# Second expert layer: double-buffered PSUM outputs for consecutive tiles and an earlier start for layer2

A Trainium2 kernel in raw Bass, reviewed for correctness before it was run.

## The reference

~~~python
import numpy as np
import jax
import jax.numpy as jnp
def _softmax(x, axis=-1):
    return jax.nn.softmax(x, axis=axis)
def _gelu(x):
    return jax.nn.gelu(x, approximate=True)
def _silu(x):
    return jax.nn.silu(x)
def _sigmoid(x):
    return jax.nn.sigmoid(x)
def _layernorm(x, axis=-1, eps=1e-05):
    m = jnp.mean(x, axis=axis, keepdims=True)
    v = jnp.var(x, axis=axis, keepdims=True)
    return (x - m) / jnp.sqrt(v + eps)
def _scatter_add(tgt, idx, src, axis=0):
    return tgt.at[idx].add(src)
def _segment_sum(src, seg, n):
    return jax.ops.segment_sum(src, seg, n)
kernel_name = 'mk_adaln_d1_jaxref_r8_be4a76'
def setup_inputs(seed: int=0):
    np.random.seed(seed)
    _w = jnp.asarray
    def _L0_attn_setup():
        import jax, jax.numpy as jnp
        import numpy as np
        def _prefix_scan_causal(x, a):
            def combine(c1, c2):
                a1, x1 = c1
                a2, x2 = c2
                return (a2 * a1, a2 * x1 + x2)
            _, h = jax.lax.associative_scan(combine, (a, x), axis=1)
            return h
        key = jax.random.key(seed)
        ks = jax.random.split(key, 4)
        B, S, D = (8, 512, 128)
        scale = 1.0 / np.sqrt(D)
        x = jax.random.normal(ks[0], (B, S, D), dtype=jnp.float32)
        Wg = jax.random.normal(ks[1], (D, D), dtype=jnp.float32) * scale
        Wv = jax.random.normal(ks[2], (D, D), dtype=jnp.float32) * scale
        Wd = jax.random.normal(ks[3], (D, D), dtype=jnp.float32) * scale
        bg = jnp.zeros((D,), jnp.float32)
        bv = jnp.zeros((D,), jnp.float32)
        bd = jnp.full((D,), 1.0, jnp.float32)
        return {'x': x, 'Wg': Wg, 'bg': bg, 'Wv': Wv, 'bv': bv, 'Wd': Wd, 'bd': bd}
    _L0_attn_in = _L0_attn_setup()
    def _L0_ffn_setup():
        import jax, jax.numpy as jnp
        import numpy as np
        D, H, O, E, TOPK = (128, 512, 128, 8, 2)
        B, L = (2, 256)
        ROUTE_SCALE = 1.0
        key = jax.random.key(seed)
        ks = jax.random.split(key, 7)
        gb = float(np.sqrt(6.0 / (E + D)))
        return {'x': jax.random.normal(ks[0], (B, L, D), dtype=jnp.float32), 'gate_w': jax.random.uniform(ks[1], (E, D), jnp.float32, -gb, gb), 'gate_b': jnp.zeros((E,), jnp.float32), 'w1': jax.random.normal(ks[2], (E, D, H), jnp.float32) * 0.02, 'b1': jnp.zeros((E, H), jnp.float32), 'w2': jax.random.normal(ks[3], (E, H, O), jnp.float32) * 0.02, 'b2': jnp.zeros((E, O), jnp.float32)}
    _L0_ffn_in = _L0_ffn_setup()
    _L0_c = _w((lambda *s: np.random.randn(*s).astype(np.float32) * 0.05)(32, 128))
    _L0_wmod = _w((lambda *s: np.random.randn(*s).astype(np.float32) * 0.05)(128, 6 * 128) * 128 ** (-0.5))
    _d = {'L0_attn_x': _L0_attn_in['x'], 'L0_attn_Wg': _L0_attn_in['Wg'], 'L0_attn_bg': _L0_attn_in['bg'], 'L0_attn_Wv': _L0_attn_in['Wv'], 'L0_attn_bv': _L0_attn_in['bv'], 'L0_attn_Wd': _L0_attn_in['Wd'], 'L0_attn_bd': _L0_attn_in['bd'], 'L0_ffn_gate_w': _L0_ffn_in['gate_w'], 'L0_ffn_gate_b': _L0_ffn_in['gate_b'], 'L0_ffn_w1': _L0_ffn_in['w1'], 'L0_ffn_b1': _L0_ffn_in['b1'], 'L0_ffn_w2': _L0_ffn_in['w2'], 'L0_ffn_b2': _L0_ffn_in['b2'], 'L0_c': _L0_c, 'L0_wmod': _L0_wmod}
    _x0 = _d['L0_attn_x']
    _d['L0_attn_x'] = jax.random.normal(jax.random.fold_in(jax.random.key(seed), 1), (32, 256, 128), dtype=_x0.dtype)
    del _x0
    return _d
def reference(L0_attn_x, L0_attn_Wg, L0_attn_bg, L0_attn_Wv, L0_attn_bv, L0_attn_Wd, L0_attn_bd, L0_ffn_gate_w, L0_ffn_gate_b, L0_ffn_w1, L0_ffn_b1, L0_ffn_w2, L0_ffn_b2, L0_c, L0_wmod):
    def _L0_attn_ref(x, Wg, bg, Wv, bv, Wd, bd):
        import jax, jax.numpy as jnp
        import numpy as np
        def _prefix_scan_causal(x, a):
            def combine(c1, c2):
                a1, x1 = c1
                a2, x2 = c2
                return (a2 * a1, a2 * x1 + x2)
            _, h = jax.lax.associative_scan(combine, (a, x), axis=1)
            return h
        g = jax.nn.sigmoid(jnp.einsum('bsd,ed->bse', x, Wg) + bg)
        a = jax.nn.sigmoid(jnp.einsum('bsd,ed->bse', x, Wd) + bd)
        v = jnp.einsum('bsd,ed->bse', x, Wv) + bv
        h = _prefix_scan_causal((1.0 - a) * v, a)
        return h * g
    def _L0_ffn_ref(x, gate_w, gate_b, w1, b1, w2, b2):
        import jax, jax.numpy as jnp
        import numpy as np
        D, H, O, E, TOPK = (128, 512, 128, 8, 2)
        B, L = (2, 256)
        ROUTE_SCALE = 1.0
        Bb, Ll, Dd = x.shape
        N = Bb * Ll
        x_flat = x.reshape(N, Dd)
        logits = x_flat @ gate_w.T + gate_b
        probs = jax.nn.softmax(logits * ROUTE_SCALE, axis=-1)
        topk_vals, topk_idx = jax.lax.top_k(probs, TOPK)
        dense_gate = jnp.zeros((N, E), probs.dtype).at[jnp.arange(N)[:, None], topk_idx].set(topk_vals)
        h = jax.nn.relu(jnp.einsum('nd,edh->neh', x_flat, w1) + b1)
        y = jnp.einsum('neh,eho->neo', h, w2) + b2
        out_flat = jnp.einsum('ne,neo->no', dense_gate, y)
        return out_flat.reshape(Bb, Ll, O)
    x = L0_attn_x
    mod = (_silu(L0_c) @ L0_wmod).reshape(L0_c.shape[0], 6, 1, -1)
    sa, ca, ga, sb, cb, gb = (mod[:, 0], mod[:, 1], mod[:, 2], mod[:, 3], mod[:, 4], mod[:, 5])
    ga = (2 * (ga >= 0) - 1) * jnp.maximum(jnp.abs(ga), 0.25)
    gb = (2 * (gb >= 0) - 1) * jnp.maximum(jnp.abs(gb), 0.25)
    h = _layernorm(x, axis=-1) * (1 + ca) + sa
    x = x + ga * _L0_attn_ref(h, L0_attn_Wg, L0_attn_bg, L0_attn_Wv, L0_attn_bv, L0_attn_Wd, L0_attn_bd)
    h = _layernorm(x, axis=-1) * (1 + cb) + sb
    x = x + gb * _L0_ffn_ref(h, L0_ffn_gate_w, L0_ffn_gate_b, L0_ffn_w1, L0_ffn_b1, L0_ffn_w2, L0_ffn_b2)
    return x
_drawn_inputs = setup_inputs
def setup_inputs(seed=0):
    import zlib
    import numpy as np
    out = dict(_drawn_inputs(seed))
    spreads = {'L0_attn_bg': (0.0, 0.8),
     'L0_attn_bv': (0.0, 0.632),
     'L0_attn_bd': (1.0, 0.6),
     'L0_ffn_gate_b': (0.0, 0.8),
     'L0_ffn_b1': (0.0, 0.8),
     'L0_ffn_b2': (0.0, 0.612)}
    factors = {'L0_ffn_gate_w': 3.684, 'L0_ffn_w1': 6.886, 'L0_ffn_w2': 5.409}
    for name, (base, spread) in spreads.items():
        noise = np.random.default_rng([zlib.crc32(name.encode()), seed]).standard_normal(out[name].shape)
        drawn = base * np.exp(spread * noise) if base else spread * noise
        out[name] = jnp.asarray(drawn.astype(out[name].dtype))
    for name, factor in factors.items():
        out[name] = (out[name] * factor).astype(out[name].dtype)
    return out
~~~

## The kernel before

This version passed the check below.

Parts that the change does not touch are left out, as marked.

~~~python
from contextlib import ExitStack
from itertools import chain
import concourse.bass as bass
from concourse import mybir
ALU = mybir.AluOpType
ACT = mybir.ActivationFunctionType
F32 = mybir.dt.float32
F16 = mybir.dt.float16
BF16 = mybir.dt.bfloat16
I32 = mybir.dt.int32
AX_X = mybir.AxisListType.X
P = 128
B, S, D = 32, 256, 128
H, E = 512, 8
HC = H // P
TOK = B * S
NT = TOK // P
GT = 4
GW = GT * P
GB = GW // S
NG = NT // GT
SGS = (3, 3, 2, 2, 2, 2, 2)
NSG = len(SGS)
FIRST = [sum(SGS[:s]) for s in range(NSG)]
LAST = [sum(SGS[:s + 1]) - 1 for s in range(NSG)]
SGT = max(SGS) * GT
RING = 10
X_CHUNKS = ((0,), (1,), (2, 3), (4, 5), (6, 7, 8, 9), (10, 11, 12, 13), (14, 15))
AHEAD = 6
BATCHES = ((-1, (0,), ()), (-1, (1, 2, 3), ()), (0, (4, 5), ())) + tuple(
    (g + 1, tuple(f for f in (g + AHEAD, g + AHEAD + 1) if f < NG), (g, g + 1)) for g in range(0, NG - 4, 2)) + tuple(
    (g, (), (g,)) for g in range(NG - 4, NG))
QUICK = (0, 1) + tuple(range(len(BATCHES) - 2, len(BATCHES)))
CHOOSE_IN = {6: 0, 9: 1, 11: 2, 13: 3, 14: 4}
PLACE_IN = {7: 0, 10: 1, 12: 2, 14: 3, 15: 4}
SCATTER_IN = {7: ((), (0,)), 8: ((1, 2), ()), 10: ((3, 4), ()), 11: ((), (5,)), 12: ((6,), (7,)), 14: ((8, 9), ()),
# ... lines 37 to 39 left out
XN_ACT = 0
WP = 512
PAIRS = E * (E - 1) // 2
TW = 2 * P
HALVES = TW // P
SPAN = TOK + TW
ROWS = (PAIRS // 2 + 1) * SPAN
PAD_J = 3
MID = (PAIRS - 1) / 2
# ... lines 49 to 53 left out
ROW = 3 * D + 4
NOTOK = 1 << 20
BUFS = 2
MIN_TURNS = TOK // TW // BUFS
MAX_TURNS = -(-(TOK // TW + PAIRS) // BUFS)
PEEL = MIN_TURNS - 1
EPS = 1e-5
ROOT = 0x5f3759df - (1 << 30) - (1 << 22)
NEG = -1e30
def adaln_moe_kernel(nc, x, Wg, bg, Wv, bv, Wd, bd, gate_w, gate_b, w1, b1, w2, b2, c, wmod, out):
    x_t = x.rearrange("b (u p) d -> p (b u) d", p=P)
    out_t = out.rearrange("b (u p) d -> p (b u) d", p=P)
    sorted_rows = nc.dram_tensor("sorted_rows", (ROWS, ROW), F32).ap()
    mod_rows = nc.dram_tensor("mod_rows", (B, D), F32).ap()
    out_rows = out.rearrange("b s d -> (b s) d")
    with ExitStack() as ctx:
        def sb(name, shape, dt=F32):
            return ctx.enter_context(nc.sbuf_tensor(name, shape, dt))
        def sem(name):
            return ctx.enter_context(nc.semaphore(name))
        bank = [ctx.enter_context(nc.psum_tensor(f"bank{i}", [P, 512], F32)) for i in range(8)]
# ... lines 75 to 118 left out
        NS = 2 * NT + 2 * AHEAD * GT
        st = sb("st", [P, NS, 6])
        rstd, nmr = sb("rstd", [P, NS]), sb("nmr", [P, NS])
        NV = 4 * GT
# ... lines 123 to 134 left out
        L = sb("L", [P, SGT, E + 1])
# ... lines 136 to 149 left out
        OH = [sb(f"OH{k}", [P, SGT, PAIRS], BF16) for k in range(2)]
# ... lines 151 to 178 left out
        over = sb("over", [P, 1])
        row_mid = sb("row_mid", [P, HALVES, P])
        drop = sb("drop", [P, HALVES, P])
        kept = sb("kept", [P, HALVES, P])
        midx = [sb(f"midx{k}", [P, HALVES], I32) for k in range(BUFS)]
        full = sb("full", [P, 1])
        padt = sb("padt", [P, ROW])
        xs_late = xs[:, NT // 2:NT, :].rearrange("p t d -> p (t d)")
        HW = HC * TW
        TD = HALVES * D
        YW = ROW - D
        def halves(t):
            return t.rearrange("p (t d) -> p t d", t=HALVES)
        hf = [w1f[:, e * HW:(e + 1) * HW].rearrange("p (c t) -> p c t", c=HC) for e in range(2)]
        hh = [[w1f[:, 2 * HW + (2 * k + e) * HW // 2:2 * HW + (2 * k + e + 1) * HW // 2].bitcast(F16).rearrange(
            "p (c t) -> p c t", c=HC) for e in range(2)] for k in range(2)]
        hl = [[w2f[:, (2 * k + e) * HW // 2:(2 * k + e + 1) * HW // 2].bitcast(F16).rearrange(
            "p (c t) -> p c t", c=HC) for e in range(2)] for k in range(2)]
        yin = [halves(xs_late[:, k * HALVES * YW:(k + 1) * HALVES * YW]) for k in range(BUFS)]
        xin = [halves(xs_late[:, 2 * HALVES * YW + k * TD:2 * HALVES * YW + (k + 1) * TD])
               for k in range(BUFS)]
        xh, xl = ([sb(f"{n}{k}", [P, TW], F16) for k in range(2)] for n in ("xh", "xl"))
        ylo, ymix, ygb, yout = ([halves(t[k][:, 0:TD]) for k in range(BUFS)] for t in (xn, hT, a, tg))
        csb_in, wmod_in, w_in, b_in = sem("csb_in"), sem("wmod_in"), sem("w_in"), sem("b_in")
        route_in, b2_in = sem("route_in"), sem("b2_in")
# ... lines 204 to 231 left out
        yps_ready, ylo_ready, yout_ready = sem("yps_ready"), sem("ylo_ready"), sem("yout_ready")
        midx_ready, ymix_ready, ygb_ready = sem('midx_ready'), sem("ymix_ready"), sem("ygb_ready")
        written = [sem(f"written{k}") for k in range(BUFS)]
        pool_turn, dve_turn, sp_turn = sem("pool_turn"), sem("dve_turn"), sem("sp_turn")
        PE_CSILU, PE_W, PE_MODA, PE_MOD, PE_GB, PE_ROUTE = range(1, 7)
# ... lines 237 to 246 left out
                               slice((g - FIRST[sg]) * GT, (stop - FIRST[sg]) * GT)))
                g = stop
            return pieces
        def uses(g):
            return g // RING
        def xrow(t):
            return xs[:, t, :]
        def x1row(t):
            return pay[:, slot(t // GT) * GT + t % GT, X10:X10 + D]
        def after(eng, signal, count):
            if not (isinstance(count, int) and count <= 0):
                eng.wait_ge(signal, count)
        def sg_of(g):
            return [f <= g <= l for f, l in zip(FIRST, LAST)].index(True)
        def batch_cols(x, n):
            _, first, second = BATCHES[n]
            if not second:
                return x[:, first[0] * GT:(first[-1] + 1) * GT]
            if not first:
                return x[:, NT + second[0] * GT:NT + (second[-1] + 1) * GT]
            return batch_pairs(x[:, first[0] * GT:first[0] * GT + 2 * (NT - AHEAD * GT)])
        def batch_pairs(x):
            if len(x.shape) == 3:
                return x.rearrange("p (b t) s -> p b t s", b=2)[:, :, 0:2 * GT, :]
            return x.rearrange("p (b t) -> p b t", b=2)[:, :, 0:2 * GT]
        def batch_part(x, n):
            _, first, second = BATCHES[n]
            x = x[:, 0:(len(first) + len(second)) * GT]
            return x.rearrange("p (b t) -> p b t", b=2) if first and second else x
        def scaled(eng, n):
            if n in QUICK:
                eng.wait_ge(quick_scales, QUICK.index(n) + 1)
            else:
                eng.wait_ge(slow_scales, sum(k not in QUICK for k in range(n + 1)))
        def scaled1(eng, g):
            scaled(eng, [g in first for _, first, _ in BATCHES].index(True))
        def scaled2(eng, g):
            scaled(eng, [g in second for _, _, second in BATCHES].index(True))
        OTHER = (NG - 4, NG - 2)
        def h2_bank(g):
            return bank[0] if g in OTHER else bank[5]
        def h2_tile(g):
            return hT[0] if g in OTHER else h2T
        def logit_bank(sg):
            return bank[6] if sg < NSG - 1 else bank[1]
        def loop_turns(eng):
            return eng.value_load(table[3:4, 0:1], min_val=MIN_TURNS, max_val=MAX_TURNS)
        def last_turn(eng):
            return eng.value_load(table[3:4, 1:2], min_val=MIN_TURNS - 1, max_val=MAX_TURNS - 1)
        def experts(eng, code):
            return [code % E, code // E]
        block = ctx.enter_context(nc.Block())
        @block.sync
        def _(sp):
            def load_x_chunk(c):
                t0, t1 = X_CHUNKS[c][0] * GT, (X_CHUNKS[c][-1] + 1) * GT
                sp.dma_start(xs[:, t0:t1, :], x_t[:, t0:t1, :]).then_inc(x_in[c], 16)
            sp.dma_start(csb[:], c).then_inc(csb_in, 16)
            load_x_chunk(0)
            sp.dma_start(wmods[:], wmod).then_inc(wmod_in, 16)
            for c_ in range(1, len(X_CHUNKS)):
                load_x_chunk(c_)
            sp.wait_ge(iota_done, 1)
            w2v = w2f[:, :].rearrange("p (e c o) -> p e c o", e=E, c=HC)
            w1v = w1f[:, :].rearrange("p (e h) -> p e h", e=E)
            pads = sorted_rows.rearrange("(j s) r -> s j r", s=SPAN)
            pad_parts = [(first, j) for j in range(0, PAIRS // 2 + 1, PAD_J) for first in (0, P)]
            for g in range(NG - 4):
                sp.wait_ge(x1_ready, g + 1)
                if g < 4:
                    sp.dma_start(w2v[:, 2 * g:2 * g + 2, :, :], w2[2 * g:2 * g + 2, :, :].rearrange(
                        "e (c p) o -> p e c o", p=P)).then_inc(w2_in[g], 16)
                elif g < 8:
                    e = 2 * (g - 4)
                    sp.dma_start(w1v[:, e:e + 2, :], w1[e:e + 2, :, :].rearrange("e d h -> d e h")).then_inc(w1_in[g - 4], 16)
                if 1 <= g <= len(pad_parts):
                    first, j = pad_parts[g - 1]
                    sp.dma_start(pads[first:first + P, j:j + PAD_J, :],
                                 padt[:, :].unsqueeze(1).to_broadcast([P, PAD_J, ROW])).then_inc(pad_out, 16)
            sp.wait_ge(table_ready, 1)
            sp.wait_ge(pad_out, 16 * len(pad_parts))
            for q in range(RING):
                sp.wait_ge(scattered[q], 16 * GT * len(range(q, FIRST[NSG - 1], RING)))
            def tile_rows(it, k):
                row = sp.value_load(table[0:1, bass.ds(it * BUFS + k, 1)], min_val=0, max_val=ROWS - TW)
                return sorted_rows[bass.ds(row, TW), :].rearrange("(t p) r -> p t r", p=P)
            def load_x(it, k):
                sp.dma_start(xin[k][:, :, :], tile_rows(it, k)[:, :, 0:D]).then_inc(x_tile_in[k], 16)
            def load_y(it, k):
                sp.dma_start(yin[k % BUFS][:, :, :], tile_rows(it, k)[:, :, D:ROW]).then_inc(y_tile_in[k % BUFS], 16)
            def reload_x(it, k):
# ... lines 338 to 373 left out
            for k in range(BUFS):
                sp.wait_ge(written[k], turns * (16 * HALVES))
                sp.sem_inc(sp_turn, 1)
        @block.gpsimd
        def _(pool):
# ... lines 379 to 401 left out
            mark(pool.memset(tt[:, 0, 0, :], 0.0))
            mark(pool.iota(drop[:, :, :].bitcast(I32), pattern=[[P, HALVES], [1, P]], base=0, channel_multiplier=0))
            join()
            mark(pool.tensor_copy(row_mid[:, :, :], drop[:, :, :].bitcast(I32)))
# ... lines 406 to 474 left out
            def write_tile(it, k):
                pool.wait_ge(yout_ready, it * BUFS + (k + 1))
                pool.sem_inc(pool_turn, 1)
                for t in range(HALVES):
                    pool.indirect_dma_start(out_rows, bass.IndirectOffsetOnAxis(midx[k][:, t:t + 1], 0),
                                            yout[k][:, t, :], None, bounds_check=TOK - 1, oob_is_err=False
# ... lines 481 to 490 left out
        def _(act):
# ... lines 492 to 503 left out
            def normalize(g):
                after(act, xnT_ready, g - 1)
                scaled1(act, g)
                for j in range(GT - XN_ACT, GT):
# ... lines 508 to 511 left out
            def modulate(g):
                act.wait_ge(xnT_ready, g + 1)
                after(act, z_ready, 3 * (g - 1))
                for b in range(GB):
                    bb = g * GB + b
# ... lines 517 to 519 left out
            def gates(g):
                k = g % 2
                act.wait_ge(z_ready, 3 * g + 1)
                after(act, r_ready, g - 1)
                act.activation(a[k][:, :], bank[2][:, :], ACT.Sigmoid, bias=bcol[:, 1:2]).then_inc(z_used, 1)
                act.wait_ge(z_ready, 3 * g + 2)
# ... lines 526 to 532 left out
            def normalize2(g):
                scaled2(act, g)
                after(act, xn2T_ready, g - 1)
                for j in range(GT):
                    t = g * GT + j
# ... lines 538 to 540 left out
            def modulate2(g):
                act.wait_ge(xn2T_ready, g + 1)
                after(act, back_ready, g if g < OTHER[0] else g - 1)
                for b in range(GB):
                    bb = g * GB + b
# ... lines 546 to 548 left out
            def payload(g):
                act.wait_ge(back_ready, g + 1)
                after(act, scattered[slot(g)], uses(g) * (16 * GT))
                act.activation(pay[:, tiles(g), 0:D], h2_bank(g)[:, :].rearrange("p (t d) -> p t d", t=GT), ACT.Copy
                               ).then_inc(h2_ready, 1)
            def copy_gb(g):
                act.wait_ge(gb_ready, g + 1)
                after(act, scattered[slot(g)], uses(g) * (16 * GT))
                act.activation(pay[:, tiles(g), GB0:GB0 + D].rearrange("p (b u) d -> p b u d", b=GB),
                               bank[4][:, 0:GB * D].rearrange("p (b d) -> p b d", b=GB).unsqueeze(2).to_broadcast(
                                   [P, GB, GT // GB, D]), ACT.Copy).then_inc(gb_copied, 1)
            def exps(sg):
                n = SGS[sg] * GT
                act.wait_ge(d_ready, sg + 1)
                act.activation(Ex[:, 0:n, :], L[:, 0:n, :], ACT.Sigmoid).then_inc(e_ready, 1)
            def w_high(n, arrived, f, hi, done):
                act.wait_ge(arrived[n // 2], 16)
                act.activation(hi[:, n * WP:(n + 1) * WP], f[:, n * WP:(n + 1) * WP], ACT.Copy).then_inc(done, 1)
            NP = E * H // WP
            if XN_ACT:
# ... lines 569 to 588 left out
                    normalize2(g)
                if turn == NG - 1:
                    normalize2(NG - 2)
                for g in MOD2_IN[turn]:
                    payload(g)
                if turn == NG - 1:
                    modulate2(NG - 2)
                copy_gb(turn)
                if turn == NG - 1:
                    payload(NG - 2)
                if 3 <= turn < 3 + NP:
                    w_high(turn - 3, w2_in, w2f, w2hi, w2_hi)
                if NG - NP <= turn:
                    w_high(turn - (NG - NP), w1_in, w1f, w1hi, w1_hi)
                if turn in CHOOSE_IN:
                    exps(CHOOSE_IN[turn])
            normalize2(NG - 1)
            exps(NSG - 2)
            modulate2(NG - 1)
            payload(NG - 1)
            exps(NSG - 1)
            act.wait_ge(dropT_ready, 1)
            act.activation(drop[:, :, :], bank[7][:, 0:TW].rearrange("p (t n) -> p t n", t=HALVES), ACT.Copy, scale=float(NOTOK)
                           ).then_inc(drop_ready, 1)
            def x_high(it, n):
                act.wait_ge(xT_ready, it * BUFS + (n + 1))
                after(act, hps_ready, it * (2 * BUFS) + (2 * n - 2))
                act.activation(xh[n % 2][:, :], bank[4 + n % 2][:, 0:TW], ACT.Copy).then_inc(xh_ready, 1)
            def experts_of(it, n):
                code = act.value_load(table[1:2, bass.ds(it * BUFS + n, 1)], min_val=0, max_val=E * E - 1)
                return experts(act, code)
            def hidden(it, n, ex):
                for e in range(2):
                    act.wait_ge(hps_ready, it * (2 * BUFS) + (2 * n + e + 1))
                    after(act, hl_ready, it * (2 * BUFS) + (2 * n - 1 + e))
                    for cc in range(HC):
                        ins = act.activation(hf[e][:, cc, :], bank[2 * e + cc // 2][:, (cc % 2) * TW:(cc % 2 + 1) * TW],
                                             ACT.Relu, bias=b1col[:, bass.ds(ex[e] * HC + cc, 1)])
                    ins.then_inc(hf_ready, 1)
            def y_low(it, n):
                k = n % BUFS
                act.wait_ge(y_tile_in[k], it * 16 + (n // BUFS * 16 + 16))
                act.wait_ge(yps_ready, it * BUFS + (n + 1))
                after(act, ymix_ready, it * BUFS + (n + 1 - BUFS))
                for t in range(HALVES):
                    ins = act.activation(ylo[k][:, t, :], bank[6 + t][:, 0:D], ACT.Copy,
                                         scale=yin[k][:, t, GATE0 - D:GATE0 - D + 1])
                ins.then_inc(ylo_ready, 1)
            act.wait_ge(table_ready, 1)
            turns = loop_turns(act)
            x_high(0, 0)
            for it in range(PEEL):
                for k in range(BUFS):
                    ex = experts_of(it, k)
                    x_high(it, k + 1)
                    hidden(it, k, ex)
                    if it * BUFS + k >= 1:
                        y_low(it, k - 1)
            with nc.Fori(PEEL, turns, engines=[act.engine], hint_back_edge=True) as it:
                for k in range(BUFS):
                    ex = experts_of(it, k)
                    x_high(it, k + 1)
                    hidden(it, k, ex)
                    y_low(it, k - 1)
            y_low(last_turn(act), BUFS - 1)
        @block.vector
        def _(dve):
            steps = 0
            def mark(ins):
                nonlocal steps
                ins.then_inc(dve_step, 1)
                steps += 1
            def join():
                dve.wait_ge(dve_step, steps)
            def step(ins):
                mark(ins)
                join()
            def marked(ins):
                mark(ins)
                return steps
            def along(work, beside):
                for _ in work:
                    next(beside, None)
            def finish(beside):
                for _ in beside:
                    pass
            def signed_clamp(dst, sg_t, ab_t, src):
                done = marked(dve.tensor_copy(dst, src))
                yield
                dve.wait_ge(dve_step, done)
                mark(dve.tensor_scalar(sg_t, dst, 0.0, 2.0, ALU.is_ge, ALU.mult))
# ... lines 680 to 713 left out
            def variances(n):
                m0, M0, m1, M1 = (batch_cols(st, n)[..., i] for i in (1, 2, 4, 5))
                df, tot, dv, df2, mhv = (batch_part(x, n) for x in (diff, total, dev, diff2, mhvar))
                dve.wait_ge(dve_step, steps)
                after(dve, slow_scales, sum(k not in QUICK for k in range(n)))
                done = marked(dve.tensor_tensor(df, m0, m1, ALU.subtract))
                mark(dve.tensor_tensor(tot, m0, m1, ALU.add))
# ... lines 721 to 751 left out
            def normalize(g):
                if XN_ACT == GT:
                    return
                after(dve, xnT_ready, g - 1)
                scaled1(dve, g)
                for j in range(GT - XN_ACT):
# ... lines 758 to 763 left out
            def scan(g):
                k = g % 2
                dve.wait_ge(z_used, 3 * g + 2)
                after(dve, r_ready, g)
                step(dve.scalar_tensor_tensor(out=u[:, :], in0=a[k][:, :], scalar=1.0, in1=vs[k][:, :],
                                              op0=ALU.subtract, op1=ALU.mult))
# ... lines 770 to 773 left out
                dve.wait_ge(z_used, 3 * g + 3)
                after(dve, rT_ready, g - 1)
                dve.tensor_tensor(r[k][:, :], tg[k][:, :], hs[:, :], ALU.mult).then_inc(r_ready, 1)
            def residual(g):
                dve.wait_ge(rT_ready, g + 1)
                after(dve, scattered[slot(g)], uses(g) * (16 * GT))
                dve.tensor_tensor(pay[:, tiles(g), X10:X10 + D], bank[4][:, :].rearrange("p (t d) -> p t d", t=GT),
                                  xs[:, g * GT:(g + 1) * GT, :], ALU.add).then_inc(x1_ready, 1)
# ... lines 782 to 785 left out
            def choose(sg):
# ... lines 787 to 790 left out
                dve.wait_ge(lg_ready, LAST[sg] + 1)
                after(dve, e_ready, sg)
                dve.tensor_tensor(Ls, logit_bank(sg)[:, 0:n * E].rearrange("p (t e) -> p t e", e=E),
                                  over_tiles(gbias[:, :], n, E), ALU.add).then_inc(L_ready, 1)
# ... lines 795 to 840 left out
                dve.wait_ge(dve_step, done)
                after(dve, rank_ready, sg - 1)
                dve.tensor_tensor(OH[sg % 2][:, 0:n, :], over_tiles(q_iota[:, :], n, PAIRS), wide(m["q"], PAIRS),
                                  ALU.is_equal).then_inc(oh_ready, 1)
# ... lines 845 to 1021 left out
            step(dve.tensor_tensor(tskip[:, :], tstart[:, :], early_tile[:, :], ALU.subtract))
            step(dve.tensor_tensor(inpair[:, 1, :], le_start[:, 1, :], le_end[:, 1, :], ALU.subtract))
            mark(dve.scalar_tensor_tensor(out=tt[:, 0, 1, :], in0=tskip[:, :], scalar=late_place[:, 0:1], in1=inpair[:, 1, :],
                                          op0=ALU.subtract, op1=ALU.mult))
            mark(dve.tensor_tensor(tt[:, 1, 1, :], inpair[:, 1, :], codes[:, :], ALU.mult))
            mark(dve.tensor_tensor(tt[:, 2, 1, :], inpair[:, 1, :], cnt[:, :], ALU.mult))
            mark(dve.tensor_tensor(tt[:, 3, 1, :], inpair[:, 1, :], off_of[:, :], ALU.mult))
            mark(dve.tensor_tensor(tt[:, 4, 1, :], inpair[:, 1, :], dir_of[:, :], ALU.mult))
            step(dve.tensor_scalar(cnti[:, 0:1], tend[:, PAIRS - 1:PAIRS], early_end[:, PAIRS - 1:PAIRS], float(BUFS - 1),
                                   ALU.add, ALU.add))
            mark(dve.tensor_reduce(sums[:, :], tt[:, :, :, :].rearrange("p n k j -> p n (k j)"), AX_X, ALU.add))
            step(dve.tensor_scalar(cntt[:, 0:1], cnti[:, 0:1], BUFS.bit_length() - 1, None, ALU.arith_shift_right))
            mark(dve.tensor_tensor(tcols[:, 3:4], cntt[:, 0:1], pidx[:, :], ALU.subtract))
            step(dve.tensor_scalar(place[:, :], sums[:, 0:1], -float(TW), None, ALU.mult))
            mark(dve.tensor_copy(tcols[:, 1:2], sums[:, 1:2]))
            step(dve.scalar_tensor_tensor(out=full[:, :], in0=sums[:, 2:3], scalar=-float(TW), in1=place[:, :],
                                          op0=ALU.add, op1=ALU.min))
            mark(dve.scalar_tensor_tensor(out=over[:, :], in0=place[:, :], scalar=TW - (TW - 1) / 2, in1=sums[:, 2:3],
                                          op0=ALU.add, op1=ALU.subtract))
            step(dve.tensor_tensor(full[:, :], full[:, :], sums[:, 4:5], ALU.mult))
            dve.tensor_tensor(tcols[:, 0:1], full[:, :], sums[:, 3:4], ALU.add).then_inc(tcols_ready, 1)
            dve.tensor_scalar(kept[:, :, :], row_mid[:, :, :], sums[:, 4:5], over[:, 0:1], ALU.mult, ALU.is_lt
                              ).then_inc(drop_made, 1)
            dve.wait_ge(tcolsT_ready, 1)
            dve.tensor_copy(table[:, :], bank[6][0:4, 0:P]).then_inc(table_ready, 1)
            def x_low(it, n):
                dve.wait_ge(xh_ready, it * BUFS + (n + 1))
                dve.tensor_tensor(xl[n % 2][:, :], bank[4 + n % 2][:, 0:TW], xh[n % 2][:, :], ALU.subtract
                                  ).then_inc(xl_ready, 1)
            def split(it, n):
                for e in range(2):
                    dve.wait_ge(hf_ready, it * (2 * BUFS) + (2 * n + e + 1))
                    after(dve, yps_ready, it * BUFS + (n - 1))
                    dve.tensor_copy(hh[n % 2][e][:, :, :], hf[e][:, :, :]).then_inc(hh_ready, 1)
                    dve.wait_ge(hh_ready, it * (2 * BUFS) + (2 * n + e + 1))
                    dve.tensor_tensor(hl[n % 2][e][:, :, :], hf[e][:, :, :], hh[n % 2][e][:, :, :], ALU.subtract
                                      ).then_inc(hl_ready, 1)
            def y_sum(it, n):
                k = n % BUFS
                after(dve, written[k], it * (16 * HALVES) + (n // BUFS * 16 * HALVES))
                dve.wait_ge(y_tile_in[k], it * 16 + (n // BUFS * 16 + 16))
                dve.tensor_tensor(midx[k][:, :].unsqueeze(2), yin[k][:, :, TOK0 - D:TOK0 - D + 1].bitcast(I32),
                                  drop[:, :, bass.ds(it * BUFS + n, 1)], ALU.max).then_inc(midx_ready, 1)
                dve.wait_ge(ylo_ready, it * BUFS + (n + 1))
                for t in range(HALVES):
                    ins = dve.scalar_tensor_tensor(out=ymix[k][:, t, :], in0=bank[6 + t][:, D:2 * D],
                                                   scalar=yin[k][:, t, GATE0 + 1 - D:GATE0 + 2 - D], in1=ylo[k][:, t, :],
                                                   op0=ALU.mult, op1=ALU.add)
                ins.then_inc(ymix_ready, 1)
                dve.wait_ge(ymix_ready, it * BUFS + (n + 1))
                dve.tensor_tensor(ygb[k][:, :, :], ymix[k][:, :, :], yin[k][:, :, GB0 - D:GB0], ALU.mult
                                  ).then_inc(ygb_ready, 1)
                dve.wait_ge(ygb_ready, it * BUFS + (n + 1))
                dve.tensor_tensor(yout[k][:, :, :], ygb[k][:, :, :], yin[k][:, :, X10 - D:X10], ALU.add
                                  ).then_inc(yout_ready, 1)
            dve.wait_ge(table_ready, 1)
            turns = loop_turns(dve)
            dve.wait_ge(w1_hi, E * H // WP)
            dve.wait_ge(w2_hi, E * H // WP)
            for n in range(1, 4):
                w_low(n, w1f, w1hi, w1lo, w1_split)
            x_low(0, 0)
            w_low(0, w2f, w2hi, w2lo, w2_split)
            w_low(1, w2f, w2hi, w2lo, w2_split)
            x_low(0, 1)
            w_low(2, w2f, w2hi, w2lo, w2_split)
            w_low(3, w2f, w2hi, w2lo, w2_split)
            split(0, 0)
            for it in range(PEEL):
                for k in range(BUFS):
                    if it * BUFS + k >= 1:
                        x_low(it, k + 1)
                        split(it, k)
                        if it * BUFS + k == 1:
                            dve.wait_ge(drop_ready, 1)
                        y_sum(it, k - 1)
            with nc.Fori(PEEL, turns, engines=[dve.engine], hint_back_edge=True) as it:
                for k in range(BUFS):
                    x_low(it, k + 1)
                    split(it, k)
                    y_sum(it, k - 1)
            y_sum(last_turn(dve), BUFS - 1)
        @block.tensor
        def _(pe):
            def turn_xn(g):
                if XN_ACT < GT:
                    pe.wait_ge(xn_ready, g + 1)
                if XN_ACT:
                    pe.wait_ge(xna_ready, g + 1)
                after(pe, hT_ready, g)
                for j in range(GT):
                    ins = pe.transpose(bank[0][:, j * P:(j + 1) * P], xn[g % 2][:, j * P:(j + 1) * P], ident[:, :])
# ... lines 1114 to 1132 left out
            def project(g, parts):
                pe.wait_ge(hT_ready, g + 1)
                for i in parts:
                    after(pe, z_used, 3 * (g - 1) + (1, 2, 0).index(i) + 1)
                    pe.matmul(bank[1 + i][:, :], wT[:, i, :], hT[g % 2][:, :], start=True, stop=True).then_inc(z_ready, 1)
            def turn_r(g):
                pe.wait_ge(r_ready, g + 1)
                after(pe, gb_copied, g)
                for j in range(GT):
                    ins = pe.transpose(bank[4][:, j * P:(j + 1) * P], r[g % 2][:, j * P:(j + 1) * P], ident[:, :])
# ... lines 1143 to 1150 left out
            def turn_xn2(g):
                pe.wait_ge(xn2_ready, g + 1)
                after(pe, h2_ready, g if g < OTHER[0] else g - 1)
                if g == OTHER[0]:
                    pe.wait_ge(hT_ready, NG)
# ... lines 1156 to 1158 left out
            def logits(g):
                sg = sg_of(g)
                pe.wait_ge(h2T_ready, g + 1)
                after(pe, L_ready, min(sg, NSG - 2))
                for j in range(GT):
                    o = ((g - FIRST[sg]) * GT + j) * E
# ... lines 1165 to 1170 left out
            def rank_rows(sg):
                n = SGS[sg] * GT
                pe.wait_ge(oh_ready, sg + 1)
                after(pe, idx_ready, sg)
                ohf = OH[sg % 2][:, 0:n, :].rearrange("p t j -> p (t j)")
                rank = bank[7][:, 0:n * PAIRS]
# ... lines 1177 to 1211 left out
            turn_xn2(NG - 3)
            turn_r(NG - 1)
            logits(NG - 3)
            turn_back(NG - 3)
            turn_xn2(NG - 2)
            spread_gb(NG - 1)
            logits(NG - 2)
            turn_back(NG - 2)
            turn_xn2(NG - 1)
            rank_rows(NSG - 2)
            logits(NG - 1)
            turn_back(NG - 1)
            pe.wait_ge(idx_ready, NSG - 1)
            pe.matmul(bank[6][:, 0:PAIRS], ones_bf[:, :], seen[:, :], start=True, stop=True).then_inc(early_ready, 1)
            rank_rows(NSG - 1)
            pe.wait_ge(idx_ready, NSG)
            pe.matmul(bank[6][:, PAIRS:2 * PAIRS], ones_bf[:, :], seen[:, :], start=True, stop=True).then_inc(cnt_ready, 1)
            pe.wait_ge(tcols_ready, 1)
            pe.transpose(bank[6][0:4, 0:P], tcols[:, :], ident[:, :]).then_inc(tcolsT_ready, 1)
            pe.wait_ge(drop_made, 1)
            for t in range(HALVES):
                ins = pe.transpose(bank[7][:, t * P:(t + 1) * P], kept[:, t, :], ident[:, :])
            ins.then_inc(dropT_ready, 1)
            pe.wait_ge(table_ready, 1)
            pe.wait_ge(setup_dve, DVE_B2)
            def turn(it, n):
                pe.wait_ge(x_tile_in[n % BUFS], it * 16 + (n // BUFS * 16 + 16))
                for t in range(HALVES):
                    ins = pe.transpose(bank[4 + n % 2][:, t * P:(t + 1) * P], xin[n % BUFS][:, t, :], ident[:, :])
                ins.then_inc(xT_ready, 1)
            def experts_of(it, n):
                code = pe.value_load(table[1:2, bass.ds(it * BUFS + n, 1)], min_val=0, max_val=E * E - 1)
                return experts(pe, code)
            def layer1(it, n, ex):
                pe.wait_ge(xl_ready, it * BUFS + (n + 1))
                for e in range(2):
                    after(pe, hf_ready, it * (2 * BUFS) + (2 * n - 1 + e))
                    for cc in range(HC):
                        o = bank[2 * e + cc // 2][:, (cc % 2) * TW:(cc % 2 + 1) * TW]
                        whi, wlo = (w[:, bass.ds(ex[e] * H + cc * P, P)] for w in (w1hi, w1lo))
                        pe.matmul(o, whi, xh[n % 2][:, :], start=True, stop=False)
                        pe.matmul(o, whi, xl[n % 2][:, :], start=False, stop=False)
                        ins = pe.matmul(o, wlo, xh[n % 2][:, :], start=False, stop=True)
                    ins.then_inc(hps_ready, 1)
            def layer2(it, n, ex):
                after(pe, ymix_ready, it * BUFS + n)
                for e in range(2):
                    pe.wait_ge(hl_ready, it * (2 * BUFS) + (2 * n + e + 1))
                    o = [bank[6 + t][:, e * D:(e + 1) * D] for t in range(HALVES)]
                    bias = b2row[:, bass.ds(ex[e] * D, D)]
                    for t in range(HALVES):
                        pe.matmul(o[t], ones16[:, :], bias, start=True, stop=False)
                    for cc in range(HC):
                        whi, wlo = (w[:, bass.ds(ex[e] * H + cc * P, D)] for w in (w2hi, w2lo))
                        for t in range(HALVES):
                            pe.matmul(o[t], hh[n % 2][e][:, cc, t * P:(t + 1) * P], whi, start=False, stop=False)
                            pe.matmul(o[t], hl[n % 2][e][:, cc, t * P:(t + 1) * P], whi, start=False, stop=False)
                        for t in range(HALVES):
                            ins = pe.matmul(o[t], hh[n % 2][e][:, cc, t * P:(t + 1) * P], wlo, start=False,
                                            stop=(cc == HC - 1))
                ins.then_inc(yps_ready, 1)
            held = [pe.alloc_register(f"held_expert{i}") for i in range(4)]
            def hold(before, now):
                for reg, value in zip(held, before + now):
                    pe.reg_mov(reg, value)
            def held_experts():
                b0, b1_, n0, n1 = (pe.snap(reg, min_val=0, max_val=E - 1) for reg in held)
                return [b0, b1_], [n0, n1]
            turns = loop_turns(pe)
            turn(0, 0)
            now = experts_of(0, 0)
            pe.wait_ge(w1_split, 1)
            for it in range(PEEL):
                for k in range(BUFS):
                    turn(it, k + 1)
                    layer1(it, k, now)
                    nxt = experts_of(it, k + 1)
                    if it * BUFS + k == 1:
                        pe.wait_ge(w2_split, 1)
                        pe.wait_ge(drop_ready, 1)
                    if it * BUFS + k >= 1:
                        layer2(it, k - 1, before)
                    before, now = now, nxt
            hold(before, now)
            with nc.Fori(PEEL, turns, engines=[pe.engine], hint_back_edge=True) as it:
                before, now = held_experts()
                for k in range(BUFS):
                    turn(it, k + 1)
                    layer1(it, k, now)
                    nxt = experts_of(it, k + 1)
                    layer2(it, k - 1, before)
                    before, now = now, nxt
                hold(before, now)
            layer2(last_turn(pe), BUFS - 1, held_experts()[0])
_INS = ["L0_attn_x", "L0_attn_Wg", "L0_attn_bg", "L0_attn_Wv", "L0_attn_bv", "L0_attn_Wd", "L0_attn_bd",
        "L0_ffn_gate_w", "L0_ffn_gate_b", "L0_ffn_w1", "L0_ffn_b1", "L0_ffn_w2", "L0_ffn_b2", "L0_c", "L0_wmod"]
_OUTS = [((B, S, D), "float32")]
def kernel(**inputs):
# ... lines 1310 to 1315 left out
    for name in _INS:
        arr = _np.ascontiguousarray(inputs[name])
        arrays[f"in_{name}_dram"] = arr
        args.append(nc.dram_tensor(f"in_{name}_dram", arr.shape, _mybir.dt.from_np(arr.dtype),
                                   kind="ExternalInput").ap())
    for i, (shape, dtype) in enumerate(_OUTS):
        dt = _mybir.dt.from_np(_np.dtype(dtype))
        args.append(nc.dram_tensor(f"out_{i}_dram", shape, dt, kind="ExternalOutput").ap())
# ... lines 1324 to 1328 left out
~~~

## The change

The second-layer output of a tile takes only half of each of banks 6 and 7, so the free half can hold the next tile. `y_part(n, t, e)` gives even and odd tiles alternate 256-column halves, and TensorE, ScalarE and VectorE all address the results through it. `layer2` then waits only for the mix of the tile two back, which used the same columns. TensorE can therefore start a tile's second layer while the previous tile is still being scaled and mixed.

~~~diff
--- before.py
+++ after.py
@@ -288,8 +288,10 @@
         def h2_tile(g):
             return hT[0] if g in OTHER else h2T
         def logit_bank(sg):
             return bank[6] if sg < NSG - 1 else bank[1]
+        def y_part(n, t, e):
+            return bank[6 + t][:, (n % BUFS * 2 + e) * D:(n % BUFS * 2 + e + 1) * D]
         def loop_turns(eng):
             return eng.value_load(table[3:4, 0:1], min_val=MIN_TURNS, max_val=MAX_TURNS)
         def last_turn(eng):
             return eng.value_load(table[3:4, 1:2], min_val=MIN_TURNS - 1, max_val=MAX_TURNS - 1)
@@ -630,9 +632,9 @@
                 act.wait_ge(y_tile_in[k], it * 16 + (n // BUFS * 16 + 16))
                 act.wait_ge(yps_ready, it * BUFS + (n + 1))
                 after(act, ymix_ready, it * BUFS + (n + 1 - BUFS))
                 for t in range(HALVES):
-                    ins = act.activation(ylo[k][:, t, :], bank[6 + t][:, 0:D], ACT.Copy,
+                    ins = act.activation(ylo[k][:, t, :], y_part(n, t, 0), ACT.Copy,
                                          scale=yin[k][:, t, GATE0 - D:GATE0 - D + 1])
                 ins.then_inc(ylo_ready, 1)
             act.wait_ge(table_ready, 1)
             turns = loop_turns(act)
@@ -1063,9 +1065,9 @@
                 dve.tensor_tensor(midx[k][:, :].unsqueeze(2), yin[k][:, :, TOK0 - D:TOK0 - D + 1].bitcast(I32),
                                   drop[:, :, bass.ds(it * BUFS + n, 1)], ALU.max).then_inc(midx_ready, 1)
                 dve.wait_ge(ylo_ready, it * BUFS + (n + 1))
                 for t in range(HALVES):
-                    ins = dve.scalar_tensor_tensor(out=ymix[k][:, t, :], in0=bank[6 + t][:, D:2 * D],
+                    ins = dve.scalar_tensor_tensor(out=ymix[k][:, t, :], in0=y_part(n, t, 1),
                                                    scalar=yin[k][:, t, GATE0 + 1 - D:GATE0 + 2 - D], in1=ylo[k][:, t, :],
                                                    op0=ALU.mult, op1=ALU.add)
                 ins.then_inc(ymix_ready, 1)
                 dve.wait_ge(ymix_ready, it * BUFS + (n + 1))
@@ -1253,12 +1255,12 @@
                         pe.matmul(o, whi, xl[n % 2][:, :], start=False, stop=False)
                         ins = pe.matmul(o, wlo, xh[n % 2][:, :], start=False, stop=True)
                     ins.then_inc(hps_ready, 1)
             def layer2(it, n, ex):
-                after(pe, ymix_ready, it * BUFS + n)
+                after(pe, ymix_ready, it * BUFS + (n + 1 - BUFS))
                 for e in range(2):
                     pe.wait_ge(hl_ready, it * (2 * BUFS) + (2 * n + e + 1))
-                    o = [bank[6 + t][:, e * D:(e + 1) * D] for t in range(HALVES)]
+                    o = [y_part(n, t, e) for t in range(HALVES)]
                     bias = b2row[:, bass.ds(ex[e] * D, D)]
                     for t in range(HALVES):
                         pe.matmul(o[t], ones16[:, :], bias, start=True, stop=False)
                     for cc in range(HC):
~~~

## The check

The check is the build for the chip, then a run in the instruction-level simulator with its race detector on. The run must end, and the outputs must be finite and agree with the reference within bounds. The ways it can end:

A. it passes
B. a data race: two accesses to the same memory (SBUF, PSUM or DRAM) that nothing orders, a PSUM bank conflict among them
C. a semaphore race: a wait that different increments can meet, or an increment or clear that is not ordered with a wait and can change what the wait sees
D. deadlock or hang: instructions wait on each other for ever, whether the build finds the cycle, the simulator stops, or the run times out
E. NaN or inf turns up in an output or on the way
F. wrong values: finite, but they differ from the reference by more than the check allows
G. a read of memory that was never written or still holds another tile's data, or an access out of bounds
H. the build refuses the kernel: no space, an operand or instruction that the hardware rules do not allow, or a check of the builder such as low-precision accumulation
I. the chip stops the program with an error

## The review, before the run

**Indices.** `(n % BUFS * 2 + e) * D` takes the values 0, 128, 256 and 384, so the last slice ends at 512 and fills the 2 KiB bank exactly. In the dynamic loop `layer2(it, k - 1, before)` passes n = -1, and -1 % 2 is 1. That is the parity of the odd tile of the turn before. The tail calls use n = 1. `y_low`, `y_sum` and `layer2` agree on parity everywhere.

**Counts.** `after(pe, ymix_ready, it * BUFS + (n + 1 - BUFS))` asks for mixes through tile n-2. For peeled tiles 0 and 1 the value is -1 and 0, and `after` skips it. In the loop at n = -1 it is 2·it - 2, with `it` at least PEEL = 15. `ymix_ready` rises once per tile, on VectorE only, so there is no semaphore race. The wait is weaker than before, so it adds no deadlock.

**Same-column reuse.** Tile n overwrites the columns of tile n-2. `y_sum(n-2)` waits for `ylo_ready`, so its `ymix_ready` increment covers both readers. This is safe.

**Accumulation bits.** `start=True` clears the written bits of the whole bank over the quadrants written. Tile n-1's groups are already closed and its data bytes stay. Within a tile, e=1 already cleared e=0's bits in the version that passed. Bank 6 and bank 7 hold separate groups. Values should be right.

**First use.** `drop` is read from bank 7 columns 0:256, and `pe.wait_ge(drop_ready, 1)` precedes `layer2(0)`. The table copy out of bank 6 precedes it through `table_ready`. In the expert loop, columns 256:512 are first written by `layer2(1)` with `start=True`.

**Other buffers.** `hh`/`hl` reuse is held by `yps_ready`, `ylo` by `ymix_ready`, and `midx`/`yout` by `written`. None of these changed.

**Bank exclusivity, the place to trust least.** The two halves are disjoint in columns, but they share a physical bank and all four quadrants. The Trainium skill's PSUM page says two engines on one bank and quadrant at once collide even at disjoint columns, reads against reads included. So `layer2(n)` must be ordered against tile n-1's readers. The removed threshold, `it * BUFS + n`, did that.

The remaining orderings before `layer2(n)` are these:
- `hl_ready` ≥ 2n+1 and then 2n+2, which comes from `split(n)`. VectorE runs `x_low(n+1)`, `split(n)`, `y_sum(n-1)`, so `split(n)` comes before the reads in question.
- `layer1(n+1)`, which waits for `x_low(n+1)` and for `hf_ready` from `hidden(n)`. ScalarE runs `hidden(n)` and then `y_low(n-1)`, again before the read.
- `turn(n+2)`, which waits for an x tile load. The SP reload code is not shown. It would close the gap only if that load were issued after a wait on tile n-1's output. That is unlikely for a two-deep x prefetch.

Take n = 2. `layer2(2)` needs `ymix_ready` ≥ 1, which tile 0's mix gives, and `hl_ready` ≥ 5. TensorE then writes columns 0:128 of banks 6 and 7. Meanwhile ScalarE may be in `y_low(1)` reading columns 256:384, and VectorE in `y_sum(1)` reading 384:512 of the same banks. No wait orders either pair.

A second pair opens as well. `y_low(n)` on ScalarE waits only for its y tile load (`y_tile_in`), `yps_ready` n+1 and `ymix_ready` n-1, so it can run beside `y_sum(n-1)` on VectorE in the same bank. Formerly `layer2(n)` ordered the two.

The rest of the expert loop keeps one engine per bank at a time: `layer1` uses banks 0-1 and 2-3 per expert with `hf_ready` waits, and x alternates banks 4 and 5. A safe double buffer here needs other banks, and all eight are in use.

Chances: A 7%, B 87%, C 1%, D 1%, E 0.5%, F 1.5%, G 0.5%, H 0.5%, I 1%.

Forecast: B

## The result

The version failed with a data race.

~~~text
PsumBankConflict: PSUM bank conflict (core 0): PE WRITE(bank6) and the earlier DVE READ(bank6) both use PSUM bank 6, partitions 0-31, and nothing orders them: the earlier instruction is DVE instruction #732 and engine PE is only synchronized with DVE instructions through #728. Two engines may not access one 2048-byte PSUM bank within the same 32-partition quadrant at the same time, reads included and whether or not their bytes overlap (here partitions 0-127 on DVE and 0-127 on PE): the bank is one single-ported RAM per partition and the hardware does not arbitrate. On trn2 the NEFF runs to completion and NRT reports TRAINIUM_NC_ERROR_TYPE_PSUM_COLLISION (NRT_EXEC_COMPLETED_WITH_ERR, code 1004), a colliding read can return corrupted data and a colliding Activation or DVE write is mostly dropped; measured for every pairing of a PE write, an Activation read or write and a DVE read or write in one block, clean across quadrants and across banks. Order the two with a semaphore wait, or put them on different banks. (neuron-cc's scheduler fences such pairs, in a pass concourse does not run; Tile serializes the accesses to each PSUM bank.)
Prior Instruction I-6605 : DVE TensorScalarPtr wait:S[ylo_ready]>=1 out=[dt.float32@hT0_set:[[512, 128], [1, 128]]] in=[dt.float32@bank6_set+128:[[512, 128], [1, 128]], dt.float32@xs_set+4353:[[8192, 128], [1, 1]], dt.float32@xn0_set:[[512, 128], [1, 128]]] op0=AluOpType.mult reverse0=False op1=AluOpType.add reverse1=False apply_transpose=False is_tensor_scalar_addr=False is_scalar_tensor_tensor=True is_tensor_tensor_scan=False negate_second_output=False 
Current Instruction I-8595 :  PE Matmult out=[dt.float32@bank6_set+256:[[512, 128], [1, 128]]] in=[dt.float16@b2row_set:R[PE_tmp_8593][[1024, 128], [1, 128]], dt.float16@ones16_set:[[128, 128], [1, 128]]] start_tensor_calc=True stop_tensor_calc=False tile_size=(128, 128) tile_position=(0, 0) 
~~~

## The repair

A later version passed the same check. Against the failing version:

~~~diff
--- before.py
+++ after.py
@@ -283,20 +283,20 @@
         def scaled2(eng, g):
             scaled(eng, [g in second for _, _, second in BATCHES].index(True))
         OTHER = (NG - 4, NG - 2)
         def h2_bank(g):
             return bank[0] if g in OTHER else bank[5]
         def h2_tile(g):
             return hT[0] if g in OTHER else h2T
         def logit_bank(sg):
             return bank[6] if sg < NSG - 1 else bank[1]
-        def y_part(n, t, e):
-            return bank[6 + t][:, (n % BUFS * 2 + e) * D:(n % BUFS * 2 + e + 1) * D]
+        def y_bank(n):
+            return bank[6 + n % BUFS]
         def loop_turns(eng):
             return eng.value_load(table[3:4, 0:1], min_val=MIN_TURNS, max_val=MAX_TURNS)
         def last_turn(eng):
             return eng.value_load(table[3:4, 1:2], min_val=MIN_TURNS - 1, max_val=MAX_TURNS - 1)
         def experts(eng, code):
             return [code % E, code // E]
         block = ctx.enter_context(nc.Block())
         @block.sync
         def _(sp):
@@ -627,19 +627,19 @@
                         ins = act.activation(hf[e][:, cc, :], bank[2 * e + cc // 2][:, (cc % 2) * TW:(cc % 2 + 1) * TW],
                                              ACT.Relu, bias=b1col[:, bass.ds(ex[e] * HC + cc, 1)])
                     ins.then_inc(hf_ready, 1)
             def y_low(it, n):
                 k = n % BUFS
                 act.wait_ge(y_tile_in[k], it * 16 + (n // BUFS * 16 + 16))
                 act.wait_ge(yps_ready, it * BUFS + (n + 1))
                 after(act, ymix_ready, it * BUFS + (n + 1 - BUFS))
                 for t in range(HALVES):
-                    ins = act.activation(ylo[k][:, t, :], y_part(n, t, 0), ACT.Copy,
+                    ins = act.activation(ylo[k][:, t, :], y_bank(n)[:, t * D:(t + 1) * D], ACT.Copy,
                                          scale=yin[k][:, t, GATE0 - D:GATE0 - D + 1])
                 ins.then_inc(ylo_ready, 1)
             act.wait_ge(table_ready, 1)
             turns = loop_turns(act)
             x_high(0, 0)
             for it in range(PEEL):
                 for k in range(BUFS):
                     ex = experts_of(it, k)
                     x_high(it, k + 1)
@@ -1060,19 +1060,19 @@
                                       ).then_inc(hl_ready, 1)
             def y_sum(it, n):
                 k = n % BUFS
                 after(dve, written[k], it * (16 * HALVES) + (n // BUFS * 16 * HALVES))
                 dve.wait_ge(y_tile_in[k], it * 16 + (n // BUFS * 16 + 16))
                 dve.tensor_tensor(midx[k][:, :].unsqueeze(2), yin[k][:, :, TOK0 - D:TOK0 - D + 1].bitcast(I32),
                                   drop[:, :, bass.ds(it * BUFS + n, 1)], ALU.max).then_inc(midx_ready, 1)
                 dve.wait_ge(ylo_ready, it * BUFS + (n + 1))
                 for t in range(HALVES):
-                    ins = dve.scalar_tensor_tensor(out=ymix[k][:, t, :], in0=y_part(n, t, 1),
+                    ins = dve.scalar_tensor_tensor(out=ymix[k][:, t, :], in0=y_bank(n)[:, TD + t * D:TD + (t + 1) * D],
                                                    scalar=yin[k][:, t, GATE0 + 1 - D:GATE0 + 2 - D], in1=ylo[k][:, t, :],
                                                    op0=ALU.mult, op1=ALU.add)
                 ins.then_inc(ymix_ready, 1)
                 dve.wait_ge(ymix_ready, it * BUFS + (n + 1))
                 dve.tensor_tensor(ygb[k][:, :, :], ymix[k][:, :, :], yin[k][:, :, GB0 - D:GB0], ALU.mult
                                   ).then_inc(ygb_ready, 1)
                 dve.wait_ge(ygb_ready, it * BUFS + (n + 1))
                 dve.tensor_tensor(yout[k][:, :, :], ygb[k][:, :, :], yin[k][:, :, X10 - D:X10], ALU.add
                                   ).then_inc(yout_ready, 1)
@@ -1253,30 +1253,31 @@
                         whi, wlo = (w[:, bass.ds(ex[e] * H + cc * P, P)] for w in (w1hi, w1lo))
                         pe.matmul(o, whi, xh[n % 2][:, :], start=True, stop=False)
                         pe.matmul(o, whi, xl[n % 2][:, :], start=False, stop=False)
                         ins = pe.matmul(o, wlo, xh[n % 2][:, :], start=False, stop=True)
                     ins.then_inc(hps_ready, 1)
             def layer2(it, n, ex):
                 after(pe, ymix_ready, it * BUFS + (n + 1 - BUFS))
                 for e in range(2):
                     pe.wait_ge(hl_ready, it * (2 * BUFS) + (2 * n + e + 1))
-                    o = [y_part(n, t, e) for t in range(HALVES)]
+                    both = y_bank(n)[:, e * TD:(e + 1) * TD]
+                    o = [both[:, t * D:(t + 1) * D] for t in range(HALVES)]
                     bias = b2row[:, bass.ds(ex[e] * D, D)]
-                    for t in range(HALVES):
-                        pe.matmul(o[t], ones16[:, :], bias, start=True, stop=False)
+                    pe.matmul(both.rearrange("p (t d) -> p t d", t=HALVES), ones16[:, :],
+                              bias.unsqueeze(1).to_broadcast([P, HALVES, D]), start=True, stop=False)
                     for cc in range(HC):
                         whi, wlo = (w[:, bass.ds(ex[e] * H + cc * P, D)] for w in (w2hi, w2lo))
                         for t in range(HALVES):
                             pe.matmul(o[t], hh[n % 2][e][:, cc, t * P:(t + 1) * P], whi, start=False, stop=False)
                             pe.matmul(o[t], hl[n % 2][e][:, cc, t * P:(t + 1) * P], whi, start=False, stop=False)
                         for t in range(HALVES):
                             ins = pe.matmul(o[t], hh[n % 2][e][:, cc, t * P:(t + 1) * P], wlo, start=False,
-                                            stop=(cc == HC - 1))
+                                            stop=(cc == HC - 1 and t == HALVES - 1))
                 ins.then_inc(yps_ready, 1)
             held = [pe.alloc_register(f"held_expert{i}") for i in range(4)]
             def hold(before, now):
                 for reg, value in zip(held, before + now):
                     pe.reg_mov(reg, value)
             def held_experts():
                 b0, b1_, n0, n1 = (pe.snap(reg, min_val=0, max_val=E - 1) for reg in held)
                 return [b0, b1_], [n0, n1]
             turns = loop_turns(pe)
~~~

## Why

**The fault.** The change shares each of banks 6 and 7 between consecutive tiles and keeps only a wait that protects columns. `y_part` puts even tiles in columns 0:256 and odd tiles in 256:512 of both banks. The wait in `layer2` became `after(pe, ymix_ready, it * BUFS + (n + 1 - BUFS))`. That orders tile n against tile n-2, which had the same columns. It does not order tile n against tile n-1, which has the same banks.

**The two instructions in the message.** The earlier one waits on `S[ylo_ready]>=1`, reads `bank6_set+128` and writes `hT0`. The threshold `it * BUFS + (n + 1)` is 1 only for tile 0, so this is the t = 0 mix of `y_sum(0, 0)`.

The later one writes `bank6_set+256` with `b2row` and `ones16` as inputs and `start_tensor_calc=True`. It is the e = 0, t = 0 bias matmul of an odd tile. Tile 3 would wait for `ymix_ready` ≥ 2, and so be ordered after tile 0's mix. The tile is therefore tile 1, issued as `layer2(1, -1, before)` in the peeled loop.

**The arithmetic.** For that call the new threshold is 2 + (-1 + 1 - 2) = 0, and `after` emits no wait. The old threshold, `it * BUFS + n`, was 2 - 1 = 1, which is exactly tile 0's mix.

What remains on TensorE is `hl_ready` ≥ 4 - 2 + 0 + 1 = 3, the e = 0 subtract of `split(0, 1)`. VectorE then still runs the e = 1 copy, the e = 1 subtract, the `midx` operation and the t = 0 mix. Counting compute instructions only, #732 is four after #728. This fits "only synchronized with DVE instructions through #728", though how the tool numbers waits is not shown.

**Other pairs.** By the printed lines, `y_low(n-1)` on ScalarE is also unordered against `layer2(n)`. So is `y_low(n)` against `y_sum(n-1)`. The message names one pair only, so whether the checker would report these is not settled.

**The repair.** `y_bank(n)` returns `bank[6 + n % BUFS]`, so one tile owns one bank, with four 128-column parts for expert and half. TensorE writing tile n and the readers of tile n-1 now use different banks. So do `y_low(n)` and `y_sum(n-1)`.

The next user of a bank is tile n+2, and the unchanged `ymix_ready` wait covers it. Within a tile, `yps_ready` and `ylo_ready` order the three engines. This cures the race and keeps the early start. The new addresses in `y_low` and `y_sum` belong to the same cure.

**The bias matmul.** This part of the repair does not touch the race, but the new layout rules out the old pair of bias matmuls that both use `start=True`. Both halves of one expert now share a bank, and a matmul with `start=True` clears the written bits of the whole bank. Two separate bias matmuls would leave half 0's bits clear. Its next matmul would then overwrite the bias instead of adding to it (not run). One matmul broadcast over both halves starts them together. The changed `stop` closes that single group once. The skill's PSUM page reports no effect of the closing flag on hardware, and whether the checker needs the change is not shown.

Restoring the old threshold with `y_part` kept should also order the pairs, at the price of the overlap. This is not run.

## On a chip

The fault would do harm on a chip whenever the two accesses overlap in time: the Trainium skill's PSUM page measures collisions between engines on one bank and quadrant even at disjoint columns, with status 1004 and mostly wrong data in the colliding read. Whether the timing of this kernel makes them overlap on a chip is not shown.

## The review in hindsight

The forecast was right and named the failing mechanism. The deciding step was to set the columns aside: "The two halves are disjoint in columns, but they share a physical bank and all four quadrants." Listing what still ordered `layer2(n)` then showed that `split(n)` and `hidden(n)` both come before the reads of tile n-1. The message's #728 agrees with that list.

One omission and one flaw stand out. The worked case, n = 2, shows pairs that are unordered by the printed lines, but the run stopped one tile earlier. The review had noted that for tiles 0 and 1 "`after` skips it", and used this for the counts, which was right, but not for the bank ordering. Computing the old threshold for `layer2(1, -1, before)` gives 1 against the new 0, which places the first unordered write at tile 1.

The flaw is the sentence "A safe double buffer here needs other banks, and all eight are in use." It assumed that each half t must keep its own bank. A tile's output is 2 experts × 2 halves × 128 = 512 columns, exactly one bank, so banks 6 and 7 suffice with one tile each. The repair does this.

## What to carry to other kernels

When a PSUM buffer is doubled by using the free columns of the same bank, check ordering by bank and quadrant, because disjoint columns do not make two engines safe there. When a semaphore threshold is lowered, list every pair that the old value ordered, and evaluate the new value at the first trips, where it can fall to zero and vanish. Giving each in-flight tile a whole bank can keep the overlap, but then check the order against the bank's next tile and recount which accumulation groups share a bank, since a starting matmul clears the written bits of the whole bank in the quadrants it writes.
